# A change to a kernel

A Trainium2 kernel in Tile. Each change is traced through the code before it is run; then its result is given, and at the end why.

## The inputs

From the reference program:

~~~python
kernel_name = 'mk_gnn_preln_d4_gnn_r32_c6fd5d'
~~~

The reference program's inputs, by name, type and shape:

~~~text
x: float32 [3125, 64]
src: int32 [103125]
dst: int32 [103125]
edge_attr_64: float32 [103125, 64]
edge_attr_64_n2: float32 [103125, 64]
edge_type_8: int32 [103125]
edge_weight: float32 [103125]
L0_gnn_W_self: float32 [2, 64, 64]
L0_gnn_W_neigh: float32 [2, 64, 64]
L0_gnn_b_neigh: float32 [2, 64]
L1_gnn_a_mu0: float32 [64]
L1_gnn_a_ls0: float32 [64]
L1_gnn_a_mu1: float32 [64]
L1_gnn_a_ls1: float32 [64]
L1_gnn_W0: float32 [64, 64]
L1_gnn_b0: float32 [64]
L1_gnn_W1: float32 [64, 64]
L1_gnn_b1: float32 [64]
L2_gnn_W1l: float32 [64, 320]
L2_gnn_b1l: float32 [320]
L2_gnn_W1r: float32 [64, 320]
L2_gnn_b1r: float32 [320]
L2_gnn_att1: float32 [5, 64]
L2_gnn_bias1: float32 [64]
L2_gnn_W2l: float32 [64, 320]
L2_gnn_b2l: float32 [320]
L2_gnn_W2r: float32 [64, 320]
L2_gnn_b2r: float32 [320]
L2_gnn_att2: float32 [5, 64]
L2_gnn_bias2: float32 [64]
L2_gnn_Wfc: float32 [64, 64]
L2_gnn_bfc: float32 [64]
L3_gnn_W1: float32 [8, 64, 64]
L3_gnn_Q1: float32 [8, 64, 4]
L3_gnn_K1: float32 [8, 64, 4]
L3_gnn_b1: float32 [64]
L3_gnn_W2: float32 [8, 64, 64]
L3_gnn_Q2: float32 [8, 64, 4]
L3_gnn_K2: float32 [8, 64, 4]
L3_gnn_b2: float32 [64]
~~~

## The kernel

This version passes the check below. Parts that the changes do not touch are left out, as marked.

~~~python
from contextlib import ExitStack
import concourse.bass as bass
import concourse.tile as tile
from concourse import mybir
from concourse._compat import with_exitstack
from concourse.masks import make_identity
F32 = mybir.dt.float32
F16 = mybir.dt.float16
BF16 = mybir.dt.bfloat16
I32 = mybir.dt.int32
AF = mybir.ActivationFunctionType
OP = mybir.AluOpType
AX = mybir.AxisListType
PSUM = bass.MemoryType.PSUM
DRAM = bass.MemoryType.DRAM
SP_ENGINE = mybir.EngineType.SP
P = 128
D = 64
# ... lines 19 to 23 left out
N_NODES = 3125
N_EDGES = 103125
NT = (N_EDGES + P - 1) // P
CT = 24
NCH = (NT + CT - 1) // CT
# ... lines 29 to 37 left out
CT0 = 16
NC0 = (NT + CT0 - 1) // CT0
W0 = 8
AC = P + WS
NBK = (N_NODES + P - 1) // P
# ... lines 43 to 45 left out
def tile_gnn_stack(ctx: ExitStack, tc: tile.TileContext, A: dict, out: bass.AP):
    assert A["x"].shape == (N_NODES, D) and A["src"].shape == (N_EDGES,)
# ... lines 48 to 53 left out
def bcast(ap, axis, n):
    shape = list(ap.shape)
    shape.insert(axis, n)
    return ap.unsqueeze(axis).to_broadcast(shape)
def row_bcast(w, n, parts=P):
    return bass.AP(tensor=w.tensor, offset=w.offset, ap=[[0, parts], [1, n]])
def view(ap, offset, dims):
    return bass.AP(tensor=ap.tensor, offset=ap.offset + offset, ap=dims)
def count_breaks(tc, A, pool):
# ... lines 63 to 66 left out
    with tc.tile_pool(name="cb", bufs=1) as sp, tc.tile_pool(name="cb_ps", bufs=1, space=PSUM) as ps:
# ... lines 68 to 72 left out
        for i, (n, e) in enumerate(((NCH, CE), (NCH2, CE2))):
# ... lines 74 to 77 left out
            ends_i.append(t)
# ... lines 79 to 85 left out
        nc.vector.tensor_scalar(hit, step, 0.0, None, op0=OP.is_equal, op1=OP.add, accum_out=good[:, 0:1])
# ... lines 87 to 97 left out
        for i, (n, top) in enumerate(((NCH, P), (NCH2, N2 - WP))):
# ... lines 99 to 103 left out
        nc.vector.tensor_scalar(more[:, 2:3], ends[:, 0, 0:1], 0.0, None, op0=OP.is_equal)
        nc.vector.tensor_scalar(more[:, 3:4], ends[:, 1, NCH2 - 1:], float(N_NODES - 1), None, op0=OP.is_equal)
# ... lines 106 to 113 left out
        nc.vector.tensor_scalar(bad, total, float(5 * N_EDGES + NCH + NCH2 + 2), None, op0=OP.not_equal)
# ... lines 115 to 118 left out
def sorted_path(ctx: ExitStack, tc: tile.TileContext, A: dict, out: bass.AP):
    nc = tc.nc
    consts = ctx.enter_context(tc.tile_pool(name="sconsts", bufs=1))
    dram = ctx.enter_context(tc.tile_pool(name="stables", bufs=1, space=DRAM))
    def tiles_of(c):
        return min(CT, NT - c * CT)
    ident = consts.tile([P, P], F32, name="ident")
    make_identity(nc, ident)
    iota = consts.tile([P, P], F32, name="iota")
    nc.gpsimd.iota(iota, pattern=[[1, P]], base=0, channel_multiplier=0, allow_small_or_imprecise_dtypes=True)
    pcol = consts.tile([P, 1], F32, name="pcol")
    nc.gpsimd.iota(pcol, pattern=[[1, 1]], base=0, channel_multiplier=1, allow_small_or_imprecise_dtypes=True)
# ... lines 131 to 136 left out
    x = consts.tile([P, NBK, D], F32, name="x")
    nc.vector.memset(x[:, NBK - 1, :], 0.0)
# ... lines 139 to 143 left out
    base0_i = consts.tile([1, NC0], I32, name="base0_i")
    base_i = consts.tile([1, NCH], I32, name="base_i")
    base2_i = consts.tile([1, NCH2], I32, name="base2_i")
    pair3_i = consts.tile([1, NPR], I32, name="pair3_i")
    step_b = consts.tile([P, NCH], F32, name="step_b")
    off_p = consts.tile([1, NCH, 2 * SC + 1], I32, name="off_p")
    off_p2 = consts.tile([1, NCH2, CT2 // 2 + 1], I32, name="off_p2")
    src_s = consts.tile([P, NS, 4], I32, name="src_s")
    src_t = consts.tile([P, NS, 4], I32, name="src_t")
    et_t = consts.tile([P, NS, 4], BF16, name="et_t")
    dl_t = consts.tile([P, NS, 4], BF16, name="dl_t")
    last_t = consts.tile([P, NS, 4], BF16, name="last_t")
    by_tile = dict(src=src_t.rearrange("p s k -> p (s k)"), et=et_t.rearrange("p s k -> p (s k)"),
                   dl=dl_t.rearrange("p s k -> p (s k)"), last=last_t.rearrange("p s k -> p (s k)"))
# ... lines 158 to 164 stand in the diff
        zeros = zp.tile([P, 1008], F32, name="zeros")
        nc.gpsimd.memset(zeros, 0.0)
        zb = zeros.bitcast(BF16)
        widths = [(f"l{i}_{l}", D, F32, 1) for i in (0, 1) for l in range(3)] + [("n_out", 1, F32, 1), ("deg", 1, F32, 1), ("l2_y", D, F32, 1), ("l3_y", D, F32, 1)]
        for l in range(2):
            widths += [(f"l2_{l}l", 5 * (D + 2) + 5 + D + 1, F32, 1), (f"l2_{l}r", 5 * (D + 2) + 5, BF16, 3),
                       (f"l3_{l}v", 8 * (D + 4), F32, 1), (f"l3_{l}q", 32, BF16, 3)]
        for name, width, dt, mul in widths:
            t = dram.tile([NR * mul, width], dt, name=name)
            tables[name] = t
            per = 2 * mul * width
            z = zeros if dt == F32 else zb
            step = 1008 if dt == F32 else 2016
# ... lines 178 to 188 left out
    def load_base(c, rows=None):
        rows = base_i if rows is None else rows
        return load_rows(rows[0:1, c:c + 1], N_NODES - 1, SP_ENGINE)[0]
# ... lines 192 to 199 left out
    def clear(acc, M, N):
        nc.tensor.matmul(acc, nil[:, :M], nil[:, :N], start=True, stop=True)
    def add_at(acc, at, width, lhsT, rhs):
        nc.tensor.matmul(acc[..., bass.ds(at, width)], lhsT, rhs, start=False, stop=True, skip_group_check=True)
    def gather(to, table, idx):
        nc.gpsimd.indirect_dma_start(out=to, out_offset=None, in_=table,
                                     in_offset=bass.IndirectOffsetOnAxis(ap=idx, axis=0))
    def by_block(table):
        return table[:NBK * P].rearrange("(b p) f -> p b f", p=P)
    def rsqrt(pool, v, shape):
        r = pool.tile(shape, F32, name="rsq_r")
        nc.scalar.activation(r, v, AF.Sqrt)
        nc.vector.reciprocal(r, r)
        y = pool.tile(shape, F32, name="rsq_y")
        nc.vector.tensor_mul(y, r, r)
        nc.vector.tensor_mul(y, y, v)
        nc.vector.tensor_scalar(y, y, -0.5, 1.5, op0=OP.mult, op1=OP.add)
        nc.vector.tensor_mul(r, r, y)
        return r
    def layernorm_relu(lp):
        h = lp.tile([P, NBK, D], F32, name="h")
        mean = lp.tile([P, NBK], F32, name="mean")
        nc.vector.tensor_reduce(mean, x, AX.X, OP.add)
        nc.vector.tensor_scalar(mean, mean, 1.0 / D, None, op0=OP.mult)
        xc = lp.tile([P, NBK, D], F32, name="xc")
        nc.vector.tensor_sub(xc, x, bcast(mean, 2, D))
        nc.scalar.activation(h, xc, AF.Square)
        var = lp.tile([P, NBK], F32, name="var")
        nc.vector.tensor_reduce(var, h, AX.X, OP.add)
        nc.vector.tensor_scalar(var, var, 1.0 / D, EPS, op0=OP.mult, op1=OP.add)
        rstd = rsqrt(lp, var, [P, NBK])
# ... lines 231 to 233 left out
    def add_result(lp, table):
        y = lp.tile([P, NBK, D], F32, name="y")
        nc.sync.dma_start(y, by_block(table))
        nc.vector.tensor_add(x, x, y)
    def edge_rows():
        dls = spm["dls"]
        w_t, lo_t, hi_t, dl0 = spm["w"], spm["lo"], spm["hi"], spm["dl0"]
        nc.sync.dma_start(cb_d.rearrange("(c s) o -> c s o", s=SC), view(A["dst"], 0, [[CE, NCH], [0, SC], [1, 1]]))
        with tc.tile_pool(name="er", bufs=2) as sp, tc.tile_pool(name="er_ps", bufs=2, space=PSUM) as ps:
            kept = []
            for s0 in range(0, NS, P):
                n = min(P, NS - s0)
                left = N_EDGES - s0 * ST
                def rows(name, ap, pad, dt=I32, ahead=0):
                    m = min(n, (left - ahead) // ST)
                    r = sp.tile([P, ST], dt, name=name)
                    if m < n:
                        nc.vector.memset(r, pad)
                        k = left - ahead - m * ST
                        nc.sync.dma_start(r[m:m + 1, :k], view(ap, (s0 + m) * ST + ahead, [[ST, 1], [1, k]]))
                    nc.sync.dma_start(r[:m], view(ap, s0 * ST + ahead, [[ST, m], [1, ST]]))
                    if dt == F32:
                        return r
                    f = sp.tile([P, ST], F32, name=name + "f")
                    nc.vector.tensor_copy(f[:n], r[:n])
                    return f
                def turn(to, of):
                    pt = ps.tile([P, 4, P], F32, name="pt")
                    for k in range(4):
                        nc.tensor.transpose(pt[:, k, :n], of(k), ident[:n, :n])
                    nc.scalar.copy(to[:, s0:s0 + n, :], pt[:, :, :n].rearrange("p k s -> p s k"))
# ... lines 265 to 268 left out
                src = rows("src", A["src"], -1)
                turn(src_s, by4(src))
                d = rows("d", A["dst"], PAD)
# ... lines 272 to 278 left out
                turn(w_t, by_tiles(rows("w", A["edge_weight"], 0.0, F32)))
                turn(src_t, by_tiles(src))
                turn(et_t, by_tiles(rows("et", A["edge_type_8"], 0)))
# ... lines 282 to 285 left out
                dn = rows("dn", A["dst"], PAD, ahead=1)
# ... lines 287 to 308 left out
    def chunk_rows():
        with tc.tile_pool(name="cr", bufs=1) as sp:
# ... lines 311 to 324 left out
            for to, of, b_, n in ((off_p, pr, b, NPR), (off_p2, pr, b2, NPR)):
# ... lines 326 to 334 left out
                if to is off_p:
# ... lines 336 to 339 left out
                    step0 = sp.tile([1, NC0], F32, name="step0")
                    nc.vector.memset(step0, 0.0)
                    nc.vector.tensor_sub(step0[:, :NC0 - 1], b0[:, 1:], b0[:, :NC0 - 1])
                    with tc.tile_pool(name="cr_ps", bufs=1, space=PSUM) as ps:
# ... lines 344 to 348 left out
                        nc.vector.tensor_copy(spm["step0"], pb0)
# ... lines 350 to 358 left out
                        at = sp.tile([NC0, CT0, W0], F32, name="at")
                        nc.vector.tensor_tensor(at, bcast(iota[:NC0, :W0], 1, CT0), bcast(r_f, 2, W0), op=OP.add)
                        pa0 = ps.tile([P, NC0], F32, name="pa0")
                        nc.tensor.transpose(pa0, at.rearrange("c t j -> c (t j)"), ident[:NC0, :NC0])
                        nc.vector.tensor_copy(spm["at0"], pa0)
    spm = {}
    def spmm_layers():
        with tc.tile_pool(name="pm", bufs=1) as pm:
# ... lines 367 to 371 left out
            step0 = pm.tile([P, NC0], F32, name="step0")
            at0 = pm.tile([P, NC0], F32, name="at0")
            spm.update(w=w_t, lo=lo_t, hi=hi_t, dl0=dl0, step0=step0, at0=at0)
            inv = pm.tile([P, NC0], F32, name="inv")
            n_in = pm.tile([P, NCH], F32, name="n_in")
            n_out_w = pm.tile([P, NCH], F32, name="n_out_w")
            n_out = pm.tile([P, NBK], F32, name="n_out")
# ... lines 379 to 381 left out
            one = pm.tile([P, 1], F32, name="one")
            nc.vector.memset(one, 1.0)
            tabs = [tables[f"l0_{l}"] for l in range(3)]
            h_l = [pm.tile([P, NBK, D], F32, name=f"h_l{l}") for l in range(2)]
            with tc.tile_pool(name="l0_h", bufs=1) as hp:
                h = layernorm_relu(hp)
                nc.sync.dma_start(by_block(tabs[0]), h)
                nc.scalar.copy(h_l[0], h)
# ... lines 390 to 393 left out
            def spmm_pass(table, steps, eps):
                M = 2 * D
                V = in_order(nc.vector)
                with tc.tile_pool(name="sm_g", bufs=18) as gp, tc.tile_pool(name="sm", bufs=2) as sp, \
                        tc.tile_pool(name="sm_ps", bufs=2, space=PSUM) as ps:
                    def noise(c):
# ... lines 400 to 403 left out
                        if full < ns:
                            nc.vector.memset(ea, 0.0)
                            e0 = (s0 + full) * ST
                            pl, rest = divmod(N_EDGES - e0, 4)
# ... lines 408 to 413 left out
                    def marks(s):
                        h = sp.tile([P, 4, P], F32, name="hit", bufs=6)
                        V.tensor_tensor(h, bcast(iota, 1, 4), bcast(dls[:, s], 2, P), op=OP.is_equal)
                        return h
                    def carried(sp, ps, st):
                        c, sums = st["c"], st["sums"]
                        if c:
                            picked = sp.tile([P, P], F32, name="picked")
                            V.scalar_tensor_tensor(picked[:M], iota[:M], step_b[:M, c - 1:c], st["before"]["sums"][:M],
                                                   op0=OP.is_equal, op1=OP.mult)
                            carry = sp.tile([P, 1], F32, name="carry")
                            V.tensor_reduce(carry[:M], picked[:M], AX.X, OP.add)
                            V.tensor_add(sums[:M, 0:1], sums[:M, 0:1], carry[:M])
                    due = {}
                    states = {}
                    after = [carried] + steps
                    ahead = {0: noise(0)}
                    mark = marks(0)
                    for n in range(NS + len(after) + 1):
                        if n < NS:
                            c, i = divmod(n, SC)
                            g = gp.tile([P, 4, M], F32, name="g")
                            for k in range(4):
                                gather(g[:, k, :D], table, idx[:, n, k:k + 1])
                            if i == 0:
                                states[c] = dict(c=c, ahead=ahead[c], acc=ps.tile([P, P], F32, name="acc"), before=states.get(c - 1))
                                if c + 1 < NCH:
                                    ahead[c + 1] = noise(c + 1)
                            st = states[c]
# ... lines 443 to 446 left out
                        for st_, step in due.pop(n, []):
                            step(sp, ps, st_)
                        if n < NS:
                            end = i == SC - 1 or n == NS - 1
                            for k in range(4):
                                nc.tensor.matmul(st["acc"][:M], g[:, k, :], h[:, k, :], start=(i == 0 and k == 0), stop=(end and k == 3))
                            if end:
                                st["sums"] = sp.tile([P, P], F32, name="sums", bufs=4)
                                nc.scalar.copy(st["sums"][:M], st["acc"][:M])
                                for j, step in enumerate(after):
                                    due.setdefault(n + 1 + j, []).append((st, step))
            def rows_out(table, base, t):
                nc.sync.dma_start(table[bass.ds(base, P), :], t)
            def dense_pass(lp, l, kept, wT, bias):
                V = in_order(nc.vector)
                Q = NBK * W0
                HT = CT0 // 2
                by_t = [t.rearrange("p s k -> p (s k)") for t in (w_t, lo_t, hi_t, dl0)]
                wt, lo, hi, dl = by_t
                with tc.tile_pool(name="dn", bufs=2) as sp, tc.tile_pool(name="dn_ps", bufs=1, space=PSUM) as ps:
                    def tiles0(c):
                        return min(CT0, NT - c * CT0)
                    def marks(c):
                        n, t0 = tiles0(c), c * CT0
                        oj = sp.tile([P, CT0, W0], F32, name="oj")
                        if n < CT0:
                            V.memset(oj, 0.0)
                        V.tensor_tensor(oj[:, :n], bcast(iota[:, :W0], 1, n), bcast(dl[:, t0:t0 + n], 2, W0), op=OP.is_equal)
                        wj = sp.tile([P, CT0, W0], F32, name="wj")
                        V.tensor_mul(wj[:, :n], oj[:, :n], bcast(wt[:, t0:t0 + n], 2, W0))
                        return oj, wj
                    def factors(c, i, wj):
                        m, t0 = min(HT, tiles0(c) - i * HT), c * CT0 + i * HT
                        ol = sp.tile([P, HT, P], F32, name="ol", bufs=3)
                        V.tensor_tensor(ol[:, :m], bcast(iota, 1, m), bcast(lo[:, t0:t0 + m], 2, P), op=OP.is_equal)
                        r = sp.tile([P, HT, Q + NBK], F32, name="r", bufs=3)
                        V.tensor_tensor(r[:, :m, Q:], bcast(iota[:, :NBK], 1, m), bcast(hi[:, t0:t0 + m], 2, NBK), op=OP.is_equal)
# ... lines 484 to 501 stand in the diff
                        ol, r = st["f"][i]
                        pa = ps.tile([P, 2, Q + NBK], F32, name="pa", bufs=3)
                        for j in range(2):
                            nc.tensor.matmul(pa[:, j], ol[:, k + j], r[:, k + j], start=True, stop=True)
# ... lines 506 to 540 stand in the diff
                            V.tensor_add(sums[:M, 0:1], sums[:M, 0:1], carry[:M])
                    def apply(st):
                        sums = st["sums"]
                        po = st["po"] = ps.tile([P, 2 * D + 1], F32, name="po")
                        nc.tensor.matmul(po[:, :D], st["hT"], wT[:, 0, :], start=True, stop=True)
                        nc.tensor.matmul(po[:, D:2 * D], sums[:D], wT[:, 1, :], start=True, stop=True)
                        if l == 0:
                            nc.tensor.matmul(po[:, 2 * D:], sums[:D + 1], e64, start=True, stop=True)
                    def rows(st):
                        c, po = st["c"], st["po"]
                        if l == 0:
                            deg = sp.tile([P, 1], F32, name="deg")
                            V.tensor_scalar(deg, po[:, 2 * D:], 1.0, None, op0=OP.max)
                            rows_out(tables["deg"], load_base(c, base0_i), deg)
                            V.reciprocal(inv[:, c:c + 1], deg)
                        hn = sp.tile([P, D], F32, name="hn")
                        V.tensor_add(hn, po[:, :D], bias)
                        V.scalar_tensor_tensor(hn, po[:, D:2 * D], inv[:, c:c + 1], hn, op0=OP.mult, op1=OP.add)
# ... lines 559 to 606 stand in the diff
                    nc.sync.dma_start(w2[:, 0, :], A["L0_gnn_W_self"][l])
                    nc.sync.dma_start(w2[:, 1, :], A["L0_gnn_W_neigh"][l])
                    bias = lp.tile([P, D], F32, name=f"bias{l}")
                    nc.sync.dma_start(bias, row_bcast(A["L0_gnn_b_neigh"][l], D))
                    wT = lp.tile([D, 2, D], F32, name=f"wT{l}")
                    with tc.tile_pool(name="l0_ps", bufs=1, space=PSUM) as ps:
                        pw = ps.tile([D, 2, D], F32, name="pw")
                        for i in range(2):
                            nc.tensor.transpose(pw[:, i, :], w2[:, i, :], ident[:D, :D])
                        nc.scalar.copy(wT, pw)
                    wTs.append(wT), biases.append(bias)
                nc.vector.memset(deg_out, 0.0)
# ... lines 619 to 638 stand in the diff
                    add_result(hp, tabs[2])
# ... lines 640 to 645 stand in the diff
                    nc.sync.dma_start(ms[D:], A[f"L1_gnn_a_ls{l}"].rearrange("(f o) -> f o", o=1))
                    nc.scalar.activation(ms[D:], ms[D:], AF.Exp)
                    wm = lp.tile([2 * D, D], F32, name=f"wm{l}")
                    for i in range(2):
                        nc.sync.dma_start(wm[i * D:(i + 1) * D], A[f"L1_gnn_W{l}"])
                    nc.vector.tensor_scalar(wm, wm, ms, None, op0=OP.mult)
                    bias = lp.tile([P, D], F32, name=f"bias{l}")
                    nc.sync.dma_start(bias, row_bcast(A[f"L1_gnn_b{l}"], D))
                    V = in_order(nc.vector)
                    def apply(sp, ps, st):
                        st["po"] = ps.tile([P, D], F32, name="po", bufs=1)
                        nc.tensor.matmul(st["po"], st["sums"], wm, start=True, stop=True)
                    def rows(sp, ps, st):
                        c = st["c"]
                        hn = st["hn"] = sp.tile([P, D], F32, name="hn")
                        V.scalar_tensor_tensor(hn, st["po"], n_in[:, c:c + 1], bias, op0=OP.mult, op1=OP.add)
                        if l == 0:
                            V.tensor_scalar(hn, hn, 0.0, n_out_w[:, c:c + 1], op0=OP.max, op1=OP.mult)
                            rows_out(tabs1[1], load_base(c), hn)
                        else:
                            m = st["m"] = sp.tile([P, 2], F32, name="m")
                            V.tensor_reduce(m[:, 0:1], hn, AX.X, OP.max)
                            V.tensor_scalar(hn, hn, m[:, 0:1], None, op0=OP.subtract)
                            nc.scalar.activation(hn, hn, AF.Exp)
                    def shares(sp, ps, st):
# ... lines 671 to 674 left out
                        rows_out(tabs1[2], load_base(st["c"]), hn)
                    spmm_pass(tabs1[l], [apply, rows] if l == 0 else [apply, rows, shares],
# ... lines 677 to 683 left out
    def turn_scores(ps, s, n, H, nxt, before, most):
        put_ends(s["am"], n, nxt, before, most)
        s["pt"] = ps.tile([P, 3 * P], F32, name="pt")
        for j in range(3):
            nc.tensor.transpose(s["pt"][:n * H, j * P:(j + 1) * P], s["am"][:, j:j + n, :].rearrange("p k h -> p (k h)"), ident)
    def scan_scores(sp, ps, s, R):
        pt, ends = s["pt"], s["ends"]
        sf = sp.tile([P, 2 * P], F32, name="sf")
        nc.vector.tensor_tensor_scan(sf[:R], ends[:R, 0, :], pt[:R, :2 * P], -BIG, op0=OP.add, op1=OP.max)
        sr = sp.tile([P, 2 * P], F32, name="sr")
        nc.vector.tensor_tensor_scan(sr[:R, ::-1], ends[:R, 1, ::-1], pt[:R, P:][:, ::-1], -BIG, op0=OP.add, op1=OP.max)
# ... lines 695 to 697 left out
        nc.tensor.transpose(s["pm"][:, :R], m[:R], ident[:R, :R])
    def in_steps(states, steps):
        for t in range(len(states) + len(steps) - 1):
            for k in reversed(range(len(steps))):
                if 0 <= t - k < len(states):
                    steps[k](states[t - k])
    def load_ends(sp, t0, n, H):
        ends = sp.tile([P, 2, 2 * P], BF16, name="ends", bufs=4)
        e0 = (t0 + 2) * P
        for i, off in ((0, e0 - P - 1), (1, e0)):
            nc.sync.dma_start(ends[:n * H, i, :], view(ends_d, off, [[P, n], [0, H], [1, 2 * P]]))
        return ends
    WR = 3 * WP
    def load_ranges(wp, t0, n, most, table, width):
# ... lines 712 to 714 left out
        for i in range(n // 2):
            row = load_rows(pair3_i[0:1, t0 // 2 + i:t0 // 2 + i + 1], 3 * (N_NODES - 1), SP_ENGINE)[0]
            nc.sync.dma_start(win[:, i, :], table[bass.ds(row, WR), :])
        return oT, win
    def mark_ranges(s):
        oT, n = s["oT"], s["n"]
        tc.keep_in_program_order(nc.vector.tensor_scalar(oT[:, :n * P], oT[:, :n * P], pcol3[:WR], None, op0=OP.is_equal))
    def layer2(y_prev):
        H, C = 5, D
        C1, C2 = C + 1, C + 2
        F = H * C2
        SW = F + H
        GW = SW + D + 1
        MS = D + 1 + H
        GT = 6
        ACT_HEADS = 4
        t_l = [tables[f"l2_{l}l"] for l in range(2)]
        t_r = [tables[f"l2_{l}r"] for l in range(2)]
        y = tables["l2_y"]
        with tc.tile_pool(name="l2", bufs=1) as lp, tc.tile_pool(name="l2_s", bufs=2) as sp, \
                tc.tile_pool(name="l2_px", bufs=2, space=PSUM) as psx, tc.tile_pool(name="l2_ps", bufs=1, space=PSUM) as ps, \
                ExitStack() as late:
# ... lines 737 to 739 left out
            nc.sync.dma_start(wsel[D + 1:], ident[:H, :H])
            for l in range(2):
# ... lines 742 to 764 left out
                att08.append(a8.rearrange("p h c -> p (h c)")), bias.append(b)
                wl.append(wlt.rearrange("p h c -> p (h c)")), wr.append(wrt.rearrange("p h c -> p (h c)")), wh.append(wht)
# ... lines 767 to 770 left out
            def row_steps(l):
                def begin(s):
                    n = s["rows"]
                    tr = s["tr"] = sp.tile([P, GW], F32, name="tr", bufs=4)
                    nc.vector.tensor_copy(tr[:n, SW:SW + D], s["hn"])
                    nc.vector.memset(tr[:n, SW + D:], 1.0)
                    nc.vector.memset(tr[:n, F:SW], 0.0)
                def turn(s):
                    n = s["rows"]
                    pt = ps.tile([P, P], F32, name="ptn")
                    nc.tensor.transpose(pt[:D + 1, :n], s["tr"][:n, SW:], ident[:n, :n])
                    hT = s["hT"] = sp.tile([D + 1, P], F32, name="hT", bufs=3)
                    nc.scalar.copy(hT[:, :n], pt[:D + 1, :n])
                def apply(s):
                    n, tr, hT = s["rows"], s["tr"], s["hT"]
                    px = psx.tile([P, 2, 512], F32, name="px")
                    nc.tensor.matmul(px[:n, 0, :F], hT[:, :n], wl[l], start=True, stop=True)
                    nc.tensor.matmul(px[:n, 1, :F], hT[:, :n], wr[l], start=True, stop=True)
                    nc.scalar.copy(tr[:n, :F], px[:n, 0, :F])
                    xr = s["xr"] = sp.tile([P, SW], F32, name="xr", bufs=4)
                    nc.scalar.copy(xr[:n, :F], px[:n, 1, :F])
# ... lines 792 to 807 left out
            with tc.tile_pool(name="l2_h", bufs=1) as hp:
# ... lines 809 to 812 left out
            gp = late.enter_context(tc.tile_pool(name="l2_g", bufs=9))
            GX = GW + H
            for l in range(2):
# ... lines 816 to 823 left out
                def score(s, i):
                    c, n = s["c"], s["n"]
                    q0 = 2 * i
                    if q0 % GT == 0:
                        s["g"].append(gp.tile([P, GT, GX], F32, name="g"))
# ... lines 829 to 866 left out
                def gather_sums(j):
                    def part(s):
# ... lines 869 to 880 left out
                        if j == 0:
                            s["at"] = load_rows(off_p2[0:1, c, :], N2 - WP, mybir.EngineType.PE)
                            s["acc"] = ps.tile([MS, H + 1, N2], F32, name="acc")
                            clear(s["acc"].rearrange("p h n -> p (h n)"), MS, (H + 1) * N2)
                        at, acc = s["at"], s["acc"]
                        for k in range(m):
                            add_at(acc, at[(k0 + k) // 2], WP, g[:, k, SW:], ao[:, k])
                        if k0 + m == n:
                            if c:
                                prev = s["before"]
                                nc.tensor.matmul(acc[:, :, 0], ident[:MS, :MS], prev["sums"][:, :, bass.ds(prev["at"][CT2 // 2], 1)],
                                                 start=False, stop=True, skip_group_check=True)
                            s["sums"] = sp.tile([MS, H + 1, N2], F32, name="sums", bufs=3)
                            nc.scalar.copy(s["sums"], acc)
                    return part
                def heads(s):
                    sums = s["sums"]
                    pn = psx.tile([P, 2, 512], F32, name="px")[:N2, 0, :H * C1 + H]
# ... lines 899 to 923 left out
                def last_turn(s):
                    pt = ps.tile([P, P], F32, name="ptn")
                    nc.tensor.transpose(pt[:D, :N2], s["hn"], ident[:N2, :N2])
                    s["hT"] = sp.tile([D + 1, P], F32, name="hT", bufs=3)
# ... lines 928 to 930 left out
                    nc.tensor.matmul(po[:N2, :D], s["hT"][:D, :N2], wf, start=True, stop=True)
# ... lines 932 to 939 left out
    def attend(items, score_begin, score, top, steps):
        nch = len(items)
        due = {}
# ... lines 943 to 948 left out
        states = {0: score_begin(0)}
# ... lines 950 to 976 left out
    def layer3(y_prev):
        R, H, C = 8, 4, D // 4
        GT = 8
        GI = 4
        RT = D + H
# ... lines 982 to 984 left out
        with tc.tile_pool(name="l3", bufs=1) as lp, tc.tile_pool(name="l3_g", bufs=9) as gp, \
                tc.tile_pool(name="l3_s", bufs=2) as sp, \
                tc.tile_pool(name="l3_px", bufs=2, space=PSUM) as psx, tc.tile_pool(name="l3_ps", bufs=1, space=PSUM) as ps:
# ... lines 988 to 1014 left out
            def row_steps(l):
                HR = R // 2
                def turn(s):
                    pt = ps.tile([P, P], F32, name="ptn")
                    nc.tensor.transpose(pt[:D], s["hn"], ident)
                    s["hT"] = sp.tile([D, P], F32, name="hT", bufs=3)
                    nc.scalar.copy(s["hT"], pt[:D])
                def apply(s):
                    hT = s["hT"]
                    px = psx.tile([P, 2, 512], F32, name="px")
                    for i in range(2):
                        nc.tensor.matmul(px[:, i, :HR * RT], hT, wc[l][:, i * HR:(i + 1) * HR, :].rearrange("i r f -> i (r f)"),
                                         start=True, stop=True)
                    vs = s["vs"] = sp.tile([P, 2, HR * RT], F32, name="vs", bufs=3)
                    nc.scalar.copy(vs, px[:, :, :HR * RT])
                    pq = px[:, 0, HR * RT:HR * RT + H * R]
                    nc.tensor.matmul(pq, hT, wq[l].rearrange("i h r -> i (h r)"), start=True, stop=True)
                    s["q"] = sp.tile([P, H * R], F32, name="q", bufs=3)
                    nc.scalar.copy(s["q"], pq)
                    s["rt"] = sp.tile([P, 3, H * R], BF16, name="rt", bufs=3)
                    nc.scalar.copy(s["rt"][:, 0, :], pq)
# ... lines 1036 to 1042 left out
            with tc.tile_pool(name="l3_h", bufs=1) as hp:
# ... lines 1044 to 1047 left out
            for l in range(2):
                rows = t_v[l].rearrange("n (r f) -> (n r) f", r=R)
# ... lines 1050 to 1058 left out
                def score(s, i):
                    c, n = s["c"], s["n"]
                    q0 = i * GI
                    if q0 % GT == 0:
                        s["g"].append(gp.tile([P, GT, RT], F32, name="g"))
# ... lines 1064 to 1098 left out
                def gather_sums(j):
                    def part(s):
# ... lines 1101 to 1111 left out
                        if j == 0:
                            s["at"] = load_rows(off_p[0:1, c, :], P, mybir.EngineType.PE)
                            s["acc"] = ps.tile([RT, AC], F32, name="acc")
                            clear(s["acc"], RT, AC)
                        at, acc = s["at"], s["acc"]
                        for k in range(m):
                            add_at(acc, at[(k0 + k) // 2], WP, g[:, k, :], oh[:, k, :])
                        if k0 + m == n:
                            if c:
                                prev = s["before"]
                                nc.tensor.matmul(acc[:, 0:1], ident[:RT, :RT], prev["sums"][:, bass.ds(prev["at"][2 * SC], 1)],
                                                 start=False, stop=True, skip_group_check=True)
                            s["sums"] = sp.tile([RT, AC], F32, name="sums", bufs=3)
# ... lines 1125 to 1152 left out
    with tc.tile_pool(name="fin", bufs=1) as fp:
# ... lines 1154 to 1157 left out
def general_path(ctx: ExitStack, tc: tile.TileContext, A: dict, out: bass.AP):
    nc = tc.nc
    N = A["x"].shape[0]
    E = A["src"].shape[0]
    NB = N // BP
# ... lines 1163 to 1165 left out
    NT = (E + NB * ST) // ST
# ... lines 1167 to 1173 left out
        return bass.AP(tensor=w.tensor, offset=w.offset, ap=[[0, parts], [1, n]])
    consts = ctx.enter_context(tc.tile_pool(name="consts", bufs=1))
    dram = ctx.enter_context(tc.tile_pool(name="tables", bufs=1, space=DRAM))
    ident = consts.tile([P, P], F32, name="ident")
    make_identity(nc, ident)
    iota = consts.tile([P, BP], F32, name="iota")
    nc.gpsimd.iota(iota, pattern=[[1, BP]], base=0, channel_multiplier=0, allow_small_or_imprecise_dtypes=True)
    pcol = consts.tile([P, 1], F32, name="pcol")
    nc.gpsimd.iota(pcol, pattern=[[1, 1]], base=0, channel_multiplier=1, allow_small_or_imprecise_dtypes=True)
# ... lines 1183 to 1188 left out
    deg_out = consts.tile([BP, NB], F32, name="deg_out")
    same = consts.tile([P, NT], F32, name="same")
# ... lines 1191 to 1193 left out
    def sort_edges():
        tab = dram.tile([P * NC, RW], F32, name="records")
        with tc.tile_pool(name="sort", bufs=1) as sp, tc.tile_pool(name="sort2", bufs=2) as s2, \
                tc.tile_pool(name="sort_ps", bufs=1, space=PSUM) as ps:
# ... lines 1198 to 1236 left out
            before = sp.tile([BP, BP], F16, name="before")
# ... lines 1238 to 1311 left out
    def rsqrt(pool, v, shape):
        r = pool.tile(shape, F32, name="rsq_r")
        nc.scalar.activation(r, v, AF.Sqrt)
        nc.vector.reciprocal(r, r)
        y = pool.tile(shape, F32, name="rsq_y")
        nc.vector.tensor_mul(y, r, r)
        nc.vector.tensor_mul(y, y, v)
        nc.vector.tensor_scalar(y, y, -0.5, 1.5, op0=OP.mult, op1=OP.add)
        nc.vector.tensor_mul(r, r, y)
        return r
    def layernorm_relu():
        with tc.tile_pool(name="ln", bufs=1) as lp:
# ... lines 1324 to 1336 left out
    def transpose_blocks(hT, a, c, pool):
        for b0 in range(0, NB, 4):
            n = min(4, NB - b0)
            pt = pool.tile([c, 4, BP], F32, name="pt")
# ... lines 1341 to 1343 left out
    def node_table(name, width):
        return dram.tile([N, width], F32, name=name)
# ... lines 1346 to 1352 left out
    def sum_pass(name, table, to, weighted=False, edge_rows=None, scale=None, shift=None):
        GA = 8
        sums = dram.tile([NT * BP, D], F32, name=f"{name}_sums")
        sums_v = sums.rearrange("(t p) f -> p t f", p=BP)
        with tc.tile_pool(name="sp", bufs=4) as sp, tc.tile_pool(name="sp_acc", bufs=3) as ap, \
                tc.tile_pool(name="sp_ps", bufs=4, space=PSUM) as ps:
            prev = ap.tile([BP, D], F32, name="zero")
            nc.vector.memset(prev, 0.0)
            acc = None
            for t in range(NT):
# ... lines 1363 to 1377 left out
                if t % GA == 0:
                    acc = ap.tile([BP, GA, D], F32, name="acc")
# ... lines 1380 to 1386 left out
    def layer0():
        with tc.tile_pool(name="l0", bufs=1) as lp:
# ... lines 1389 to 1391 left out
            some = lp.tile([BP, NB], F32, name="some")
            nc.vector.tensor_scalar(some, deg_in, 0.0, None, op0=OP.is_gt)
            nc.vector.tensor_mul(inv, inv, some)
            for l in range(2):
# ... lines 1396 to 1402 left out
                both = lp.tile([BP, NB, 2 * D], F32, name="both")
# ... lines 1404 to 1407 left out
                with tc.tile_pool(name="l0_ps", bufs=2, space=PSUM) as ps:
# ... lines 1409 to 1416 left out
    def dense(ps, hT, w, bias, relu, to=None):
# ... lines 1418 to 1420 left out
            po = ps.tile([BP, 8, D], F32, name="po")
# ... lines 1422 to 1426 left out
    def layer1():
        with tc.tile_pool(name="l1", bufs=1) as lp:
# ... lines 1429 to 1437 left out
            for l in range(2):
# ... lines 1439 to 1454 left out
                with tc.tile_pool(name="l1_ps", bufs=2, space=PSUM) as ps:
# ... lines 1456 to 1466 left out
    def attention_pass(name, H, C, RT, table, idx_word, node_rows, NW, scores):
        F = H * (C + 1)
        AW = F + H
        GA = 2
        assert NT % GA == 0
        sums = dram.tile([NT * BP, AW], F32, name=f"{name}_sums")
        sums_v = sums.rearrange("(t p) f -> p t f", p=BP)
        with tc.tile_pool(name="ap", bufs=3) as sp, tc.tile_pool(name="ap_g", bufs=3 if RT > P else 4) as gp, \
                tc.tile_pool(name="ap_acc", bufs=3) as ap, \
                tc.tile_pool(name="ap_ps", bufs=1, space=PSUM) as ps, \
                tc.tile_pool(name="ap_ps2", bufs=2, space=PSUM) as ps2:
# ... lines 1478 to 1480 left out
            acc = None
            for t in range(NT):
# ... lines 1483 to 1507 left out
                if t % GA == 0:
                    acc = ap.tile([BP, GA, AW], F32, name="acc")
# ... lines 1510 to 1529 left out
                old = sp.tile([BP, H, C + 1], F32, name="old")
# ... lines 1531 to 1536 left out
    def layer2():
        H, C = 5, D
        F = H * (C + 1)
        with tc.tile_pool(name="l2", bufs=1) as lp:
            for l in (1, 2):
# ... lines 1542 to 1562 left out
                with tc.tile_pool(name="l2_w", bufs=2) as wp, tc.tile_pool(name="l2_ps", bufs=2, space=PSUM) as ps:
                    hT = wp.tile([D + 1, N], F32, name="hT", bufs=1)
# ... lines 1565 to 1591 left out
                sums = attention_pass(f"l2_{l}", H, C, F, t_l, 0, t_r, H * C, scores)
# ... lines 1593 to 1623 left out
            with tc.tile_pool(name="l2_f", bufs=1) as fp, tc.tile_pool(name="l2_fps", bufs=2, space=PSUM) as ps:
                hT = fp.tile([D, N], F32, name="hT")
# ... lines 1626 to 1633 left out
        with tc.tile_pool(name="l3", bufs=1) as lp:
# ... lines 1635 to 1664 left out
                    hT = wp.tile([D + 1, N], F32, name="hT", bufs=1)
# ... lines 1666 to 1721 left out
    arrays, aps = {}, {}
# ... lines 1723 to 1734 left out
~~~

## The check

Each version is built for the chip and then run in the instruction-level simulator with its race detector on. The run must end, and the outputs must be finite and agree with the reference within bounds. A version can fail by a data race, a semaphore race, a deadlock, NaN or inf, wrong values, a read of memory that it has not written, or a refusal by the build. The simulator fills memory that was never written with NaN and refuses most reads of bytes that still belong to an earlier tile. Tile gives a tile its slot at its first write; tiles of one tag take their slots in the order in which the code first writes them, while other ready work may be reordered; a deadlock over slots is found when the kernel is built. The race detector takes semaphore waits and drains, with what follows from them, as order. Queue order serves between TensorE's matmuls and transposes, except in the row-tile case below; on another engine it does not order a compute instruction's write after an earlier compute instruction's read, whatever the distance. It also counts as data races, when nothing orders them, two engines on one PSUM bank and 32-partition quadrant, reads included; two matmuls from different row tiles of one tiling mode into one bank and quadrant; and two Pool instructions in which different Q7 cores both read or both write the same 16 partitions, the cores being counted from each operand's start partition. A wait on an engine's compute instruction covers its earlier compute instructions. Most reads of SBUF or PSUM bytes last written under another tensor's name are refused, padding included.

## Change 1, to the kernel above

~~~diff
--- before.py
+++ after.py
@@ -158,7 +158,7 @@
     deg_out = consts.tile([P, NBK], F32, name="deg_out")
     ends_d = dram.tile([(4 * NS + 4) * P], BF16, name="ends_d")
     cb_d = dram.tile([NCH * SC, 1], I32, name="cb_d")
-    a_d = dram.tile([NC0, P, NBK, P], F32, name="a_d")
+    a_d = dram.tile([(NC0 + 1) // 2, P, NBK, 2 * P], F32, name="a_d")
     dl_d = dram.tile([4 * NS * P], BF16, name="dl_d")
     tables = {}
     with tc.tile_pool(name="zero", bufs=1) as zp:
@@ -484,18 +484,19 @@
                         V.tensor_tensor(r[:, :m, :Q].rearrange("p t (h j) -> p t h j", h=NBK), bcast(r[:, :m, Q:], 3, W0),
                                         bcast(wj[:, i * HT:i * HT + m], 2, NBK), op=OP.mult)
                         return ol, r
+                    arrays = {}
                     def begin(c):
-                        st = dict(c=c, n=tiles0(c), a=kept[c] if c < KEPT_N else sp.tile([P, NBK, P], F32, name="a", bufs=2 if l == 0 else 4))
-                        if l:
-                            if c >= KEPT_N:
-                                nc.sync.dma_start(st["a"], a_d[c])
-                        else:
-                            if st["n"] < CT0:
-                                nc.vector.memset(st["a"], 0.0)
+                        p, i = divmod(c, 2)
+                        if i == 0:
+                            arrays[p] = kept[p] if p < len(kept) else sp.tile([P, NBK, 2 * P], F32, name="a", bufs=2)
+                            if l and p >= len(kept):
+                                nc.sync.dma_start(arrays[p], a_d[p])
+                        st = dict(c=c, n=tiles0(c), a=arrays[p][:, :, i * P:(i + 1) * P])
+                        if l == 0:
+                            if i == 0 and c + 2 > NC0 or st["n"] < CT0:
+                                nc.vector.memset(arrays[p], 0.0)
                             st["oj"], st["wj"] = marks(c)
                             st["f"] = [factors(c, 0, st["wj"])]
-                        hw = st["hw"] = sp.tile([P, D], F32, name="hw", bufs=5)
-                        nc.sync.dma_start(hw, tabs[l][bass.ds(load_base(c, base0_i), P), :])
                         return st
                     def build(st, q):
                         i, k = divmod(2 * q, HT)
@@ -506,35 +507,42 @@
                         to = st["a"][:, :, 2 * q * W0:(2 * q + 2) * W0].rearrange("p h (t j) -> p t h j", t=2)
                         nc.scalar.copy(to, pa[:, :, :Q].rearrange("p t (h j) -> p t h j", h=NBK))
                         nc.scalar.copy(st["cnt"][:, 2 * q:2 * q + 2], pa[:, :, Q:])
-                    def contract(st, b):
+                    sums_of = {}
+                    def contract(p, b):
                         if b == 0:
-                            st["pv"] = ps.tile([P, D + 1], F32, name="pv", bufs=2)
-                        nc.tensor.matmul(st["pv"][:, :D], st["a"][:, b], h_l[l][:, b], start=(b == 0), stop=(b == NBK - 1))
-                    def contracted(st):
-                        M = D
+                            sums_of[p] = ps.tile([D, 2 * P], F32, name="pv", bufs=2)
+                        nc.tensor.matmul(sums_of[p], h_l[l][:, b], arrays[p][:, b], start=(b == 0), stop=(b == NBK - 1))
+                    def contracted(p):
+                        v = sp.tile([D, 2 * P], F32, name="vT")
+                        nc.scalar.copy(v, sums_of[p])
+                        sums_of[p] = v
+                    def turned(st):
+                        c = st["c"]
+                        M = st["M"] = D if l else D + 1
+                        pt = ps.tile([P, D + 1], F32, name="pn")
+                        nc.tensor.transpose(pt[:, :D], sums_of[c // 2][:, c % 2 * P:(c % 2 + 1) * P], ident[:D, :D])
                         if l == 0:
-                            M = D + 1
-                            nc.tensor.matmul(st["pv"][:, D:], st["oj"].rearrange("p t j -> p (t j)"), one, start=True, stop=True)
-                        st["v"] = sp.tile([P, D + 1], F32, name="v")
-                        nc.scalar.copy(st["v"][:, :M], st["pv"][:, :M])
-                        st["M"] = M
-                        sel = st["sel"] = sp.tile([P, P], F32, name="sel")
-                        V.tensor_scalar(sel, iota, at0[:, st["c"]:st["c"] + 1], None, op0=OP.is_equal)
+                            nc.tensor.matmul(pt[:, D:], st["oj"].rearrange("p t j -> p (t j)"), one, start=True, stop=True)
+                        st["v"] = sp.tile([P, D + 1], F32, name="v", bufs=3)
+                        nc.scalar.copy(st["v"][:, :M], pt[:, :M])
+                        sel = st["sel"] = sp.tile([P, P], F32, name="sel", bufs=3)
+                        V.tensor_scalar(sel, iota, at0[:, c:c + 1], None, op0=OP.is_equal)
+                        hw = st["hw"] = sp.tile([P, D], F32, name="hw", bufs=4)
+                        nc.sync.dma_start(hw, tabs[l][bass.ds(load_base(c, base0_i), P), :])
                     def merge(st):
                         M = st["M"]
-                        acc = ps.tile([P, P], F32, name="acc")
-                        nc.tensor.matmul(acc[:M], st["v"][:, :M], st["sel"], start=True, stop=True)
+                        acc = ps.tile([P, 2, P], F32, name="acc")
+                        nc.tensor.matmul(acc[:M, 0], st["v"][:, :M], st["sel"], start=True, stop=True)
                         st["sums"] = sp.tile([P, P], F32, name="sums", bufs=4)
-                        nc.scalar.copy(st["sums"][:M], acc[:M])
-                        pt = ps.tile([D, P], F32, name="pt")
-                        nc.tensor.transpose(pt, st["hw"], ident)
+                        nc.scalar.copy(st["sums"][:M], acc[:M, 0])
+                        nc.tensor.transpose(acc[:D, 1], st["hw"], ident)
                         st["hT"] = sp.tile([D, P], F32, name="hT")
-                        nc.scalar.copy(st["hT"], pt)
+                        nc.scalar.copy(st["hT"], acc[:D, 1])
                     def carried(st):
                         c, M, sums = st["c"], st["M"], st["sums"]
                         if c:
                             picked = sp.tile([P, P], F32, name="picked")
-                            V.scalar_tensor_tensor(picked[:M], iota[:M], step0[:M, c - 1:c], st["before"]["sums"][:M],
+                            V.scalar_tensor_tensor(picked[:M], iota[:M], step0[:M, c - 1:c], states[c - 1]["sums"][:M],
                                                    op0=OP.is_equal, op1=OP.mult)
                             carry = sp.tile([P, 1], F32, name="carry")
                             V.tensor_reduce(carry[:M], picked[:M], AX.X, OP.add)
@@ -559,48 +567,51 @@
                         if l == 0:
                             V.tensor_scalar(hn, hn, 0.0, None, op0=OP.max)
                         rows_out(tabs[l + 1], load_base(c, base0_i), hn)
-                    KEPT_N = len(kept)
+                    lag = 1 - l
+                    np_ = (NC0 + 1) // 2
+                    due = {}
                     states = {0: begin(0)}
-                    for c in range(NC0 + 4):
-                        st, old = states.get(c), states.get(c - 1)
-                        if st:
-                            st["before"] = old
-                        if c + 1 < NC0 and l:
-                            states[c + 1] = begin(c + 1)
-                        todo = list(range(NBK)) if (old if l == 0 else st) else []
-                        of = old if l == 0 else st
+                    for n in range(2 * (np_ + lag) + 6):
+                        st = states.get(n)
+                        p, i = divmod(n, 2)
+                        p -= lag
+                        todo = []
+                        if 0 <= p < np_:
+                            todo = [(p, b) for b in (range(NBK // 2) if i == 0 else range(NBK // 2, NBK))]
+                        if l and n + 1 < NC0:
+                            states[n + 1] = begin(n + 1)
                         if l == 0 and st:
                             st["cnt"] = sp.tile([P, CT0, NBK], F32, name="cnt")
                             pairs = st["n"] // 2
                             for q in range(pairs):
                                 if q == 0 and st["n"] > HT:
-                                    st["f"].append(factors(c, 1, st["wj"]))
-                                if q == min(4, pairs - 1) and c + 1 < NC0:
-                                    states[c + 1] = begin(c + 1)
+                                    st["f"].append(factors(n, 1, st["wj"]))
+                                if q == min(4, pairs - 1) and n + 1 < NC0:
+                                    states[n + 1] = begin(n + 1)
                                 build(st, q)
-                                for b in todo[:4]:
-                                    contract(old, b)
-                                todo = todo[4:]
-                            if c >= KEPT_N:
-                                nc.sync.dma_start(a_d[c], st["a"])
+                                for t in todo[:2]:
+                                    contract(*t)
+                                todo = todo[2:]
+                            if n // 2 >= len(kept) and (n % 2 or n == NC0 - 1):
+                                nc.sync.dma_start(a_d[n // 2], arrays[n // 2])
                             red = sp.tile([P, NBK], F32, name="red")
                             V.tensor_reduce(red, st["cnt"][:, :st["n"]].rearrange("p t h -> p h t"), AX.X, OP.add)
                             V.tensor_add(deg_out, deg_out, red)
-                        for b in todo:
-                            contract(of, b)
-                        off = 1 if l == 0 else 0
-                        late = [states.get(c - off - k) for k in range(4)]
-                        if late[3]:
-                            rows(late[3])
-                        if late[2]:
-                            carried(late[2]), apply(late[2])
-                        if late[1]:
-                            merge(late[1])
-                        if late[0]:
-                            contracted(late[0])
+                        for t in todo:
+                            contract(*t)
+                        for f in (rows, carried, apply, merge, turned):
+                            for s_ in due.pop((n, f), []):
+                                f(s_)
+                        if 0 <= p < np_ and i == 1:
+                            contracted(p)
+                            both = [states[c] for c in (2 * p, 2 * p + 1) if c < NC0]
+                            for j, s_ in enumerate(both):
+                                for k, f in ((1, turned), (2 + j, merge), (3 + j, carried), (3 + j, apply), (4 + j, rows)):
+                                    due.setdefault((n + k, f), []).append(s_)
+                    assert not due
             with tc.tile_pool(name="l0", bufs=1) as lp:
-                KEPT = 4
-                kept = [lp.tile([P, NBK, P], F32, name=f"kept{c}") for c in range(KEPT)]
+                KEPT = 2
+                kept = [lp.tile([P, NBK, 2 * P], F32, name=f"kept{c}") for c in range(KEPT)]
                 wTs, biases = [], []
                 for l in range(2):
                     w2 = lp.tile([D, 2, D], F32, name=f"w2{l}")
@@ -619,20 +630,15 @@
                 for l in range(2):
                     dense_pass(lp, l, kept, wTs[l], biases[l])
                     if l == 0:
-                        with tc.tile_pool(name="nrm2", bufs=1) as np_:
-                            v = np_.tile([P, NBK], F32, name="v2")
-                            nc.vector.tensor_scalar(v, deg_out, 1.0, None, op0=OP.max)
-                            r = rsqrt(np_, v, [P, NBK])
-                            nc.vector.tensor_scalar(v, deg_out, 0.0, None, op0=OP.is_gt)
-                            nc.vector.tensor_mul(n_out, r, v)
                         nc.sync.dma_start(h_l[1], by_block(tabs[1]))
-                        n_out_d, deg_d = tables["n_out"], tables["deg"]
-                        nc.sync.dma_start(n_out_d[:NBK * P].rearrange("(b p) o -> p (b o)", p=P), n_out)
-                        for c in range(NCH):
-                            nc.sync.dma_start(n_out_w[:, c:c + 1], n_out_d[bass.ds(load_base(c), P), :])
-                            nc.sync.dma_start(n_in[:, c:c + 1], deg_d[bass.ds(load_base(c), P), :])
-                        with tc.tile_pool(name="nrm", bufs=1) as np_:
-                            nc.vector.tensor_copy(n_in, rsqrt(np_, n_in, [P, NCH]))
+                with tc.tile_pool(name="nrm", bufs=1) as np_:
+                    n_out_d, deg_d = tables["n_out"], tables["deg"]
+                    v = np_.tile([P, NBK], F32, name="v2")
+                    nc.vector.tensor_scalar(v, deg_out, 1.0, None, op0=OP.max)
+                    r = rsqrt(np_, v, [P, NBK])
+                    nc.vector.tensor_scalar(v, deg_out, 0.0, None, op0=OP.is_gt)
+                    nc.vector.tensor_mul(n_out, r, v)
+                    nc.sync.dma_start(n_out_d[:NBK * P].rearrange("(b p) o -> p (b o)", p=P), n_out)
             tabs1 = [tables[f"l1_{l}"] for l in range(3)]
             with tc.tile_pool(name="l1", bufs=1) as lp:
                 with tc.tile_pool(name="l1_h", bufs=1) as hp:
@@ -640,6 +646,11 @@
                     h = layernorm_relu(hp)
                     nc.vector.tensor_mul(h, h, bcast(n_out, 2, D))
                     nc.sync.dma_start(by_block(tabs1[0]), h)
+                for c in range(NCH):
+                    nc.sync.dma_start(n_in[:, c:c + 1], deg_d[bass.ds(load_base(c), P), :])
+                    nc.sync.dma_start(n_out_w[:, c:c + 1], n_out_d[bass.ds(load_base(c), P), :])
+                with tc.tile_pool(name="nrm2", bufs=1) as np_:
+                    nc.vector.tensor_copy(n_in, rsqrt(np_, n_in, [P, NCH]))
                 for l in range(2):
                     ms = lp.tile([2 * D, 1], F32, name=f"ms{l}")
                     nc.sync.dma_start(ms[:D], A[f"L1_gnn_a_mu{l}"].rearrange("(f o) -> f o", o=1))
~~~

### Trace

1. Hunks in order.
 - `a_d` becomes `[(NC0 + 1) // 2, P, NBK, 2 * P]`.
 - `begin` shares one array per two chunks: tag `a`, bufs 2, 25 × 256 × 4 = 25600 bytes.
 - `contract` swaps operands, giving `pv` as `[D, 2P]`. `contracted` copies it to `vT`. The new `turned` transposes it back through `pn`, and takes over the `oj` count matmul, `v`, `sel` and the `hw` load.
 - `merge` puts both products into one `acc` tile.
 - `carried` reads `states[c - 1]`.
 - The main loop uses `lag`, `np_` and the table `due`.
 - `kept` becomes two double arrays.
 - The `n_out` work moves after both layers, and the `n_in`/`n_out_w` loads move into `l1`.

2. Constants. NT = ceil(103125/128) = 806. NC0 = ceil(806/16) = 51, so the last chunk, c=50, has 6 tiles and its pair p=25 has one member. NBK = 25, Q = 200, np_ = 26. `a_d` has 26 rows, indexed 0..25.

3. Is every array column written before it is read? A full chunk has 8 builds, each writing 2 × W0 = 16 columns at `i * P`, so 128 columns. Chunk 50 has i=0 and 52 > 51, so `nc.vector.memset(arrays[p], 0.0)` zeroes all 256 columns, and its three builds write 48 of them. The store at n=50 fires by `n == NC0 - 1`; other stores fire at odd n, after both halves. For p < 2 the data stays in `kept`. No column is left unwritten.

4. Arithmetic. `nc.tensor.matmul(sums_of[p], h_l[l][:, b], arrays[p][:, b], ...)` contracts 128 partitions with M=64 and N=256, giving the old product transposed. `turned` takes the `[64,128]` half and transposes it with `ident[:D, :D]` to `[128,64]`, which is the old `pv[:, :D]`. Column D is the same `oj` matmul as before. The values agree.

5. PSUM for l=0: `pa` 3 banks (1800 bytes each), `pv` 2 (1024), `pn` 1, `acc` 1, `po` 1, total 8 of 8. The `pv` accumulation has its bank to itself, so no foreign start flag clears its bits, which the Trainium skill's PSUM page says would silently lose a partial sum. In `pn` and `acc` each product is a single start/stop matmul; a later start clears bits and not data. In `acc`, the transpose into half 1 meets the ACT copy of half 0 in the same bank; both belong to one tile, so Tile's bank tracking orders them. The K=64 transpose and the K=128 matmul in `pn` both start at row 0.

6. Loop ends. For l=0, p=0 is contracted at n=2,3 after chunks 0 and 1 are built; p=25 at n=52,53. Its `rows` come at 57, and p=24's second at 56; the range ends at 59. For l=1, p=25 ends at n=51 and `rows` at 55; the range ends at 57. `assert not due` holds.

7. Slots of `a`, l=0. arrays[4] is first written at n=8; arrays[2] was contracted at n=6,7. arrays[25] is written early by the memset at n=49, q=4, while arrays[23] still has contracts from q=4 on. Those need only builds of chunk 49, whose factors were issued at q=0, and the memset is a bare `nc.vector` call. They can run first. For l=1 the load of arrays[4] stands at n=7, after arrays[2]'s contracts at 4,5.

8. `oj` is the suspicious tag: it keeps the pool's bufs=2, while its last reader moved to `turned`, at n=4 for chunks 0 and 1. `oj(2)` is written at n=1 and must wait for `turned(0)`. Is there a cycle? `turned(0)` needs contract(0), which needs builds 0 and 1, which need `factors(1,1)`; that is issued at n=1, q=0, before `oj(2)` at q=4. So V's program order does not close a cycle. The contracts stand after builds of chunk 2 in the code, but PE is not put under `in_order`, and ready work may move ahead.

9. Further along the same chain.
 - `oj(4)` needs `turned(2)`: `pn` is freed by the copy of v(1). This holds.
 - `oj(5)` needs the matmul of `turned(3)`: `pn` is freed by v(2), the third `v` slot. This holds.
 - Only then come sel(0) and sel(1), at the end of n=4.
 - `oj(6)` needs `turned(4)`: `pn` waits for v(3), which needs v(0) freed by merge(0), which needs sel(0). That is already behind in V's order.

 In general `oj(k)`, at n=k-1, leans on merge(k-6), whose sel is at n=k-2 or k-3. That merge needs `acc` from merge(k-7), whose hT needs apply(k-9), whose `carried` is at n=k-3; `po` needs rows(k-10), also at n=k-3. All precede `oj(k)`. The overlap is poor, but no cycle appears.

10. Other tags. `sums` (4): sums(c) is last read by carried(c+1), one n after its own carry, and merges come one per n. `hT` (2) is read by `apply`, which runs before the next `merge` in the tuple order. `po`: `rows` runs before `apply` within one n. `sel` (3), `hw` (4), `vT` (2) and `cnt` (2) are freed in time. The carry order c, c+1 at n+3, n+4, n+5 is right.

11. SBUF. In l=0 `a` grows by 25600 bytes and `vT` by 2048; `kept` stays at 51200. Visible `dn` tags come to about 100 KB. With `kept`, `h_l` and visible constants the sum comes close to 208 KiB, but the dtypes of `w_t, lo_t, hi_t, dl0` and other tiles stand in lines left out. The total cannot be formed; the risk stays open.

12. Moved norms. `deg_out` is complete after l=0; `n_out` is computed before `tensor_mul(h, h, bcast(n_out, 2, D))`. `deg_d` was written in l=0 and `n_out_d` just before; both are Tile DRAM tiles, so the loads are ordered. `n_in` is fully loaded before `rsqrt`. The `hw` loads read `tabs[l]` while `rows` writes `tabs[l + 1]`.

13. Weighing. No printed line gives a wrong value, an unwritten read or an unordered access. The riskiest access is the late read of `oj`, closed by `factors(1,1)` preceding `oj(2)` and by PE being free to reorder. What remains is a refusal for space in l=0 or a slot deadlock, neither shown by the printed lines. The forecast is a pass.

Verdict before the run: it passes the check (chance of passing: 64 in 100).

### Result

The version passed the check. It also gave the right result on a Trainium2 chip.

## Why change 1 passed

A near version deadlocked:

~~~text
DeadlockException: Deadlock detected!
Tile po_1207 (needed by I-1208, InstMatmult from kernel.py::553) is waiting for a slot of tag 'po' (without tag= or offset=, a tile's tag is its name) of pool 'dn_ps' (bufs=1); all of that tag's slots are held by po_1123.
Tile hT_1333 (needed by I-1334, InstTensorCopy from kernel.py::540) is waiting for a slot of tag 'hT' (without tag= or offset=, a tile's tag is its name) of pool 'dn' (bufs=2); all of that tag's slots are held by hT_1121, hT_1205.
[cut]
~~~

From that version to this one:

~~~diff
--- before.py
+++ after.py
@@ -600,6 +600,7 @@
                         for t in todo:
                             contract(*t)
-                        for f, s_ in due.pop(n, []):
-                            f(s_)
+                        for f in (rows, carried, apply, merge, turned):
+                            for s_ in due.pop((n, f), []):
+                                f(s_)
                         if 0 <= p < np_ and i == 1:
                             contracted(p)
@@ -607,5 +608,5 @@
                             for j, s_ in enumerate(both):
                                 for k, f in ((1, turned), (2 + j, merge), (3 + j, carried), (3 + j, apply), (4 + j, rows)):
-                                    due.setdefault(n + k, []).insert(0, (f, s_))
+                                    due.setdefault((n + k, f), []).append(s_)
                     assert not due
             with tc.tile_pool(name="l0", bufs=1) as lp:
~~~

The tightest place is tag `po`, which has one slot. `apply` of one chunk writes it while `rows` of the chunk before must still read it. The loop `for f in (rows, carried, apply, merge, turned)` settles this: within one n, `rows` frees `po`, `carried` finishes `sums`, `apply` reads `sums` and `hT`, and only then does `merge` ask for another `hT`.

The near version used `insert(0, (f, s_))`, which put later entries first. At four trips after a pair's `contracted`, the order became the next pair's `merge`, the odd chunk's `apply`, its `carried`, then the even chunk's `rows`. So `apply` waits for `po` held until that `rows`. `V = in_order(nc.vector)` puts that `rows` behind `carried`, and the `tensor_add` into `sums` in `carried` must follow the read that `apply` was traced to make. That is a cycle. The message shows it as `po_1207` waiting on `po_1123`. Likely `hT_1121` is the stuck chunk's, awaiting the same `apply`, which is why `hT_1333` waits too.

The deciding rule comes from the code, the one-slot tag and the in-order Vector calls; the message confirms it. The replaced loop had the same protection, running `rows(late[3])`, then `carried(late[2]), apply(late[2])`, then `merge(late[1])`.

The trace in hindsight. The forecast was right. Step 10 decided it: "`rows` runs before `apply` within one n", together with `apply` before the next `merge`, is the order the near version lacked. Step 13 ranked the late read of `oj` as riskiest instead; steps 8 and 9 hold on recount.

Step 7 is false in "Those need only builds of chunk 49": arrays[23] holds chunks 46 and 47, so its contracts need those builds, already traced by n=49.

The other counts recompute, among them 8 PSUM banks and `rows` ending at 57 and 55. Step 11 left the space total open because lines are left out; the result settles that it fits. Step 8 rested on PE work moving ahead; the build found no slot deadlock.

To carry over. When pipeline stages are rescheduled through a table, list the stage order inside one trip and check that the reader of each single-slot tag is traced before its next writer, and that an in-place update is traced before its consumer.
